# A change to a kernel

A Trainium2 kernel in raw Bass. Each change is traced through the code before it is run; then its result is given, and at the end why.

## The inputs

From the reference program:

~~~python
kernel_name = 'mk_gnn_preln_d1_gnn_r32_4bff94'
_drawn_inputs = setup_inputs
def setup_inputs(seed: int=0):
    np.random.seed(seed)
    _w = jnp.asarray
    def _rec_inputs():
        import jax
        import jax.numpy as jnp
        _gk = jax.random.key(seed)
        x = -1.686e-05 + 1 * jax.random.normal(jax.random.fold_in(_gk, 1), (3125, 160), jnp.float32)
        _s = jax.random.randint(jax.random.fold_in(_gk, 2), (25000,), 0, 3125, jnp.int32)
        _d = jax.random.randint(jax.random.fold_in(_gk, 3), (25000,), 0, 3125, jnp.int32)
        _loop = jnp.arange(3125, dtype=jnp.int32)
        src = jnp.concatenate([_s, _d, _loop])
        dst = jnp.concatenate([_d, _s, _loop])
        _o = jnp.argsort(dst, stable=True)
        src = src[_o]
        dst = dst[_o]
        edge_attr_4 = -0.000107899 + 1.00008 * jax.random.normal(jax.random.fold_in(_gk, 11), (53125, 4), jnp.float32)
        edge_attr_8 = jax.random.uniform(jax.random.fold_in(_gk, 12), (53125, 8), jnp.float32, 0.0, 1)
        return (x, src, dst, edge_attr_4, edge_attr_8)
    x, src, dst, edge_attr_4, edge_attr_8 = _rec_inputs()
    def _L0_gnn_setup():
        import jax, jax.numpy as jnp
        import numpy as np
        N = 50000
        E = 25000
        MUL0 = 64
        MUL1 = 32
        NB = 8
        HID = 64
        WNUM = MUL0 + MUL0 + MUL1 + MUL1
        D_IN = MUL0 + 3 * MUL1
        AVG_DEG = E / N
        key = jax.random.key(seed)
        ks = jax.random.split(key, 16)
        p = lambda i, s: jax.random.normal(ks[i], s, jnp.float32)
        return {'node_features': p(0, (N, D_IN)), 'edge_sh': p(1, (E, 4)), 'edge_embed': jax.random.uniform(ks[2], (E, NB), jnp.float32), 'W1_s': p(3, (MUL0, MUL0)), 'W1_v': p(4, (MUL1, MUL1)), 'fc_w1': p(5, (NB, HID)), 'fc_b1': jnp.zeros((HID,), jnp.float32), 'fc_w2': p(6, (HID, WNUM)) * 0.1, 'fc_b2': jnp.zeros((WNUM,), jnp.float32), 'W2_s': p(7, (96, 96)), 'W2_v': p(8, (96, MUL1)), 'Wsc_s': p(9, (MUL0, 96)), 'Wsc_v': p(10, (MUL1, MUL1)), 'edge_index': jax.random.randint(ks[11], (2, E), 0, N)}
    _L0_gnn_all = _L0_gnn_setup()
    _L0_gnn_in = {k: v for k, v in _L0_gnn_all.items() if k in ('W1_s', 'W1_v', 'fc_w1', 'fc_b1', 'fc_w2', 'fc_b2', 'W2_s', 'W2_v', 'Wsc_s', 'Wsc_v')}
    del _L0_gnn_all
    return {'x': x, 'src': src, 'dst': dst, 'edge_attr_4': edge_attr_4, 'edge_attr_8': edge_attr_8, 'L0_gnn_W1_s': _L0_gnn_in['W1_s'], 'L0_gnn_W1_v': _L0_gnn_in['W1_v'], 'L0_gnn_fc_w1': _L0_gnn_in['fc_w1'], 'L0_gnn_fc_b1': _L0_gnn_in['fc_b1'], 'L0_gnn_fc_w2': _L0_gnn_in['fc_w2'], 'L0_gnn_fc_b2': _L0_gnn_in['fc_b2'], 'L0_gnn_W2_s': _L0_gnn_in['W2_s'], 'L0_gnn_W2_v': _L0_gnn_in['W2_v'], 'L0_gnn_Wsc_s': _L0_gnn_in['Wsc_s'], 'L0_gnn_Wsc_v': _L0_gnn_in['Wsc_v']}
def setup_inputs(seed=0):
    import zlib
    import numpy as np
    out = dict(_drawn_inputs(seed))
    spreads = {'L0_gnn_fc_b1': (0.0, 0.1), 'L0_gnn_fc_b2': (0.0, 0.1)}
    factors = {}
    for name, (base, spread) in spreads.items():
        noise = np.random.default_rng([zlib.crc32(name.encode()), seed]).standard_normal(out[name].shape)
        drawn = base * np.exp(spread * noise) if base else spread * noise
        out[name] = jnp.asarray(drawn.astype(out[name].dtype))
    for name, factor in factors.items():
        out[name] = (out[name] * factor).astype(out[name].dtype)
    return out
~~~

## The kernel

This version passes the check below.

~~~python
from contextlib import ExitStack
import concourse.bass as bass
from concourse import mybir
F32 = mybir.dt.float32
F32R = mybir.dt.float32r
BF16 = mybir.dt.bfloat16
I32 = mybir.dt.int32
ALU = mybir.AluOpType
ACT = mybir.ActivationFunctionType
AX = mybir.AxisListType
N = 3125
E = 53125
D = 160
S0, V0, NC = 64, 32, 3
VD = V0 * NC
NB, HID, WN = 8, 64, 192
TE = 128
QT = 4
NQ = -(-E // (TE * QT))
NT = NQ * QT
EP = NT * TE
SLOTS = 4
NI = NQ // SLOTS
WIN = 16
AC = 4
ES = 3
EW = EP * NB // 128
NTN = 125
NN = N // NTN
EPS = 1e-5
WARM = 11
assert NI * SLOTS == NQ and NN * NTN == N
def build(nc, x, src_t, dst_t, dst_q, sh_t, emb_t, w1s, w1v, fc1, fb1, fc2, fb2, w2s, w2v, wscs, wscv, out):
    ctx = ExitStack()
    with ctx:
        def sb(name, shape, dt=F32):
            return ctx.enter_context(nc.sbuf_tensor(name, shape, dt))
        def sem(name):
            return ctx.enter_context(nc.semaphore(name))
        x_sb = sb("x_sb", [NTN, NN, D])
        h_sb = sb("h_sb", [NTN, NN, D])
        hT1 = sb("hT1", [128, NN, NTN])
        hT2 = sb("hT2", [V0, NN, NTN])
        ident = sb("ident", [128, 128])
        wt1 = sb("wt1", [128, D])
        wt2 = sb("wt2", [V0, V0])
        wsc1 = sb("wsc1", [128, WN])
        wsc2 = sb("wsc2", [V0, V0])
        wo0 = sb("wo0", [128, 160])
        wo1 = sb("wo1", [128, WN])
        wo2 = sb("wo2", [128, V0])
        fc1_in = sb("fc1_in", [NB, HID])
        fc1_hi = sb("fc1_hi", [NB, HID], F32R)
        fc1_lo = sb("fc1_lo", [NB, HID], F32R)
        fc1_sb = sb("fc1_sb", [2 * ES * NB, 128], F32R)
        fb1_sb = sb("fb1_sb", [128, 1])
        fc2_sb = sb("fc2_sb", [128, WN])
        fb2_row = sb("fb2_row", [1, WN])
        fb2_parts = sb("fb2_parts", [1, 3, WN], BF16)
        fb2_sb = sb("fb2_sb", [128, WN], BF16)
        ones = sb("ones", [128, 128], BF16)
        src_sb = sb("src_sb", [128, NT + QT], I32)
        dstrel = sb("dstrel", [128, NT + QT])
        sh_sb = sb("sh_sb", [128, NT + QT, 4])
        iota = sb("iota", [128, WIN, 4])
        base = sb("base", [1, NT])
        base_i = sb("base_i", [1, NT], I32)
        widest_i = sb("widest_i", [1, 1], I32)
        agg = sb("agg", [128, (N + WIN) * AC])
        ps = ctx.enter_context(nc.psum_tensor("ps", [128, 8, 512], F32))
        table = nc.dram_tensor("table", [N, D], F32, kind="Internal").ap()
        emb_d = nc.dram_tensor("emb_d", [ES, 128, EW], F32, kind="Internal").ap()
        dmin_d = nc.dram_tensor("dmin_d", [NQ, QT], F32, kind="Internal").ap()
        spread_d = nc.dram_tensor("spread_d", [NQ, QT], F32, kind="Internal").ap()
        agg_v = agg[:, 0:N * AC].rearrange("p (n c) -> p n c", c=AC)
        xv = x.rearrange("(t p) d -> p t d", p=NTN)
        outv = out.rearrange("(t p) d -> t p d", p=NTN)
        def vec(ap):
            return ap.rearrange("p (m c) -> p c m", c=NC)
        tmp = ctx.enter_context(ExitStack())
        def sbt(name, shape, dt=F32):
            return tmp.enter_context(nc.sbuf_tensor(name, shape, dt))
        stats = sbt("stats", [NTN, NN, 6])
        meanvar = sbt("meanvar", [NTN, NN, 2])
        rstd = sbt("rstd", [NTN, NN])
        nmr = sbt("nmr", [NTN, NN])
        eps = sbt("eps", [NTN, 1])
        tab = sbt("tab", [NTN, 5, D])
        dst_sb = sbt("dst_sb", [128, NT], I32)
        minb = sbt("minb", [128, NT])
        dq = sbt("dq", [NQ, QT, TE], I32)
        dmin = sbt("dmin", [NQ, QT])
        dmax = sbt("dmax", [NQ, QT])
        spread = sbt("spread", [NQ, QT])
        spreadrow = sbt("spreadrow", [1, NT])
        widest = sbt("widest", [1, 1])
        e_in = sbt("e_in", [128, EW])
        e_hi = sbt("e_hi", [128, EW], F32R)
        e_lo = sbt("e_lo", [128, EW], F32R)
        s_x, s_emb0, s_idx, s_dq, s_w, s_zero = (sem("s_" + n) for n in ("x", "emb0", "idx", "dq", "w", "zero"))
        s_eps, s_ident, s_iota, s_ones = (sem("s_" + n) for n in ("eps", "ident", "iota", "ones"))
        s_stat, s_std, s_rstd, s_h, s_hT, s_hTsb = (sem("s_" + n) for n in ("stat", "std", "rstd", "h", "hT", "hTsb"))
        s_tabps, s_tabsb, s_scaled, s_dve = (sem("s_" + n) for n in ("tabps", "tabsb", "scaled", "dve"))
        s_tabw = [sem(f"s_tabw{i}") for i in range(5)]
        s_mm, s_mmout, s_mmb, s_mmrow, s_spread = (sem("s_" + n) for n in ("mm", "mmout", "mmb", "mmrow", "spread"))
        s_ein, s_esplit, s_eout, s_fin, s_fsplit, s_fput = (
            sem("s_" + n) for n in ("ein", "esplit", "eout", "fin", "fsplit", "fput"))
        wloads = [
            (wt1[0:S0, 0:S0], w1s), (wt1[64:96, 64:96], w1v), (wt1[96:128, 96:128], w1v), (wt2[:, :], w1v),
            (wsc1[0:S0, 0:96], wscs), (wsc1[64:96, 96:128], wscv), (wsc1[96:128, 128:160], wscv), (wsc2[:, :], wscv),
            (wo0[0:64, 0:96], w2s[0:S0, :]), (wo0[64:96, 96:128], w2v[S0:96, :]), (wo0[96:128, 128:160], w2v[S0:96, :]),
            (wo1[0:32, 160:192], w2v[S0:96, :]), (wo1[32:64, 0:96], w2s[S0:96, :]), (wo1[64:128, 96:128], w2v[0:S0, :]),
            (wo2[64:128, :], w2v[0:S0, :]),
            (fb1_sb[0:HID, :], fb1), (fb1_sb[HID:128, :], fb1), (fc2_sb[0:HID, :], fc2), (fc2_sb[HID:128, :], fc2),
        ]
        with nc.Block() as block:
            @block.sync
            def _(sp):
                sp.dma_start(x_sb[:, 0:NN, :], xv).then_inc(s_x, 16)
                sp.dma_start(fc1_in[:, :], fc1).then_inc(s_fin, 16)
                sp.dma_start(fb2_row[:, :], fb2).then_inc(s_fin, 16)
                sp.dma_start(e_in[:, :], emb_t.rearrange("k (a n) -> (k a) n", n=EW)).then_inc(s_ein, 16)
                sp.wait_ge(s_zero, 1)
                for dst, w in wloads:
                    sp.dma_start(dst, w).then_inc(s_w, 16)
                sp.wait_ge(s_fsplit, 1)
                for half in range(2):
                    for part, w in enumerate((fc1_hi, fc1_hi, fc1_lo)):
                        row = (half * ES + part) * NB
                        sp.dma_start(fc1_sb[row:row + NB, half * HID:(half + 1) * HID].bitcast(F32),
                                     w[:, :].bitcast(F32)).then_inc(s_fput, 16)
                    for part in range(3):
                        row = 64 * half + part
                        sp.dma_start(fb2_sb[row:row + 1, :], fb2_parts[:, part, :]).then_inc(s_fput, 16)
                sp.wait_ge(s_esplit, 2)
                for part, e in enumerate((e_hi, e_lo, e_hi)):
                    sp.dma_start(emb_d[part], e[:, :].bitcast(F32)).then_inc(s_eout, 16)
                for t in range(NN):
                    sp.wait_ge(s_tabsb, t + 1)
                    sp.dma_start(table[t * NTN:(t + 1) * NTN, :], tab[:, t % 5, :]).then_inc(s_tabw[t % 5], 16)
                for i in range(5):
                    sp.wait_ge(s_tabw[i], 16 * 5)
                sp.wait_ge(s_fput, 16 * 12)
                sp.wait_ge(s_eout, 16 * ES)
            @block.gpsimd
            def _(pool):
                nc.gpsimd.memset(ident[:, :], 0.0).then_inc(s_ident, 1)
                pool.wait_ge(s_ident, 1)
                nc.gpsimd.affine_select(out=ident[:, :], in_=ident[:, :], compare_op=ALU.not_equal, fill=1.0, base=0,
                                        pattern=[[-1, 128]], channel_multiplier=1).then_inc(s_ident, 1)
                nc.gpsimd.iota(iota[:, :, :], pattern=[[1, WIN], [0, 4]], base=0, channel_multiplier=0,
                               allow_small_or_imprecise_dtypes=True).then_inc(s_iota, 1)
                nc.gpsimd.memset(ones[:, :], 1.0)
                nc.gpsimd.memset(src_sb[:, NT:], 0)
                pool.wait_ge(s_ein, 16)
                nc.gpsimd.tensor_copy(e_hi[:, :], e_in[:, :]).then_inc(s_esplit, 1)
                pool.wait_ge(s_esplit, 1)
                nc.gpsimd.tensor_tensor(e_lo[:, :], e_in[:, :], e_hi[:, :].bitcast(F32), ALU.subtract).then_inc(s_esplit, 1)
                nc.gpsimd.memset(agg[:, :], 0.0).then_inc(s_ones, 1)
                pool.wait_ge(s_iota, 1)
                pool.wait_ge(s_ones, 1)
            @block.scalar
            def _(act):
                def table_rows(t):
                    act.wait_ge(s_tabps, t + 1)
                    if t >= 5:
                        act.wait_ge(s_tabw[t % 5], 16 * (t // 5))
                    nc.scalar.copy(tab[:, t % 5, :], ps[0:NTN, 4 + t % 2, 0:D]).then_inc(s_tabsb, 1)
                act.dma_start(dq[:, :, :], dst_q).then_inc(s_dq, 16)
                act.dma_start(src_sb[:, 0:NT], src_t).then_inc(s_idx, 16)
                act.dma_start(dst_sb[:, :], dst_t).then_inc(s_idx, 16)
                act.dma_start(sh_sb[:, :, :], sh_t).then_inc(s_idx, 16)
                act.wait_ge(s_mm, 1)
                act.dma_start(dmin_d, dmin[:, :]).then_inc(s_mmout, 16)
                act.dma_start(spread_d, spread[:, :]).then_inc(s_mmout, 16)
                act.wait_ge(s_mmout, 32)
                flat = dmin_d.rearrange("q t -> (q t)").unsqueeze(0)
                act.dma_start(minb[:, :], flat.broadcast_to([128, NT])).then_inc(s_mmb, 16)
                act.dma_start(base[:, :], flat).then_inc(s_mmb, 16)
                act.dma_start(spreadrow[:, :], spread_d.rearrange("q t -> (q t)").unsqueeze(0)).then_inc(s_mmb, 16)
                act.wait_ge(s_eps, 1)
                for t in range(NN):
                    if t % 5 == 0:
                        act.wait_ge(s_stat, t // 5 + 1)
                        nc.scalar.activation(rstd[:, t:t + 5], meanvar[:, t:t + 5, 1], ACT.Sqrt,
                                             bias=eps[:, 0:1]).then_inc(s_std, 1)
                        act.wait_ge(s_rstd, t // 5 + 1)
                    r, m = rstd[:, t:t + 1], nmr[:, t:t + 1]
                    nc.scalar.activation(h_sb[:, t, 0:S0], x_sb[:, t, 0:S0], ACT.Relu, bias=m, scale=r)
                    nc.scalar.activation(h_sb[:, t, S0:D].rearrange("p (c m) -> p c m", c=NC), vec(x_sb[:, t, S0:D]),
                                         ACT.Relu, bias=m, scale=r).then_inc(s_h, 1)
                    if t >= 5:
                        table_rows(t - 5)
                for t in range(NN - 5, NN):
                    table_rows(t)
            @block.vector
            def _(dve):
                def h_columns(t):
                    dve.wait_ge(s_hT, t + 1)
                    nc.vector.tensor_copy(hT1[:, t, :], ps[:, t % 2, 0:NTN])
                    nc.vector.tensor_copy(hT2[:, t, :], ps[0:V0, 2 + t % 2, 0:NTN]).then_inc(s_hTsb, 1)
                chain = [0]
                def link(ins):
                    chain[0] += 1
                    ins.then_inc(s_dve, 1)
                    dve.wait_ge(s_dve, chain[0])
                nc.vector.memset(wt1[:, :], 0.0)
                nc.vector.memset(wsc1[:, :], 0.0)
                nc.vector.memset(wo0[:, :], 0.0)
                nc.vector.memset(wo1[:, :], 0.0)
                nc.vector.memset(fc1_sb[:, :].bitcast(F32), 0.0)
                nc.vector.memset(fb2_sb[:, :], 0.0)
                nc.vector.memset(eps[:, :], EPS).then_inc(s_eps, 1)
                nc.vector.memset(wo2[:, :], 0.0)
                nc.vector.memset(dstrel[:, NT:], 0.0).then_inc(s_zero, 1)
                dve.wait_ge(s_dq, 16)
                nc.vector.tensor_reduce(dmin[:, :], dq[:, :, :], AX.X, ALU.min)
                link(nc.vector.tensor_reduce(dmax[:, :], dq[:, :, :], AX.X, ALU.max))
                nc.vector.tensor_tensor(spread[:, :], dmax[:, :], dmin[:, :], ALU.subtract).then_inc(s_mm, 1)
                dve.wait_ge(s_fin, 32)
                link(nc.vector.tensor_copy(fc1_hi[:, :], fc1_in[:, :]))
                nc.vector.tensor_tensor(fc1_lo[:, :], fc1_in[:, :], fc1_hi[:, :].bitcast(F32), ALU.subtract)
                for part in range(3):
                    link(nc.vector.tensor_copy(fb2_parts[:, part, :], fb2_row[:, :]))
                    if part < 2:
                        link(nc.vector.tensor_tensor(fb2_row[:, :], fb2_row[:, :], fb2_parts[:, part, :], ALU.subtract))
                nc.vector.memset(eps[:, :], EPS).then_inc(s_fsplit, 1)
                dve.wait_ge(s_x, 16)
                for g in range(NN // 5):
                    sl = slice(5 * g, 5 * g + 5)
                    for t in range(5 * g, 5 * g + 5):
                        ins = nc.vector.bn_stats(stats[:, t, :], x_sb[:, t, :])
                    link(ins)
                    for t in range(5 * g, 5 * g + 5):
                        ins = nc.vector.bn_aggr(meanvar[:, t, :], stats[:, t, :])
                    ins.then_inc(s_stat, 1)
                    dve.wait_ge(s_std, g + 1)
                    link(nc.vector.reciprocal(rstd[:, sl], rstd[:, sl]))
                    nc.vector.scalar_tensor_tensor(nmr[:, sl], meanvar[:, sl, 0], -1.0, rstd[:, sl],
                                                   ALU.mult, ALU.mult).then_inc(s_rstd, 1)
                    if g == 0:
                        dve.wait_ge(s_w, 16 * len(wloads))
                        a, b = S0 ** -0.5, V0 ** -0.5
                        c = (2.0 / 96.0) ** 0.5
                        for ap, k in ((wt1[0:64, :], a), (wt1[64:128, :], b), (wt2[:, :], b), (wsc1[0:64, :], a),
                                      (wsc1[64:128, :], b), (wsc2[:, :], b), (wo0[:, :], c), (wo1[:, 96:192], c),
                                      (wo1[:, 0:96], c * 3.0 ** -0.5), (wo2[:, :], c)):
                            ins = nc.vector.tensor_scalar_mul(ap, ap, k)
                        ins.then_inc(s_scaled, 1)
                    if g >= 1:
                        for t in range(5 * g - 5, 5 * g):
                            h_columns(t)
                for t in range(NN - 5, NN):
                    h_columns(t)
                dve.wait_ge(s_idx, 48)
                dve.wait_ge(s_mmb, 48)
                link(nc.vector.scalar_tensor_tensor(dstrel[:, 0:NT], dst_sb[:, :], float(WIN), minb[:, :],
                                                    ALU.add, ALU.subtract))
                nc.vector.tensor_scalar_add(base[:, :], base[:, :], -float(WIN))
                link(nc.vector.tensor_reduce(widest[:, :], spreadrow[:, :], AX.X, ALU.max))
                nc.vector.tensor_scalar_add(widest_i[:, :], widest[:, :], 1.0).then_inc(s_spread, 1)
                dve.wait_ge(s_spread, 1)
            @block.tensor
            def _(pe):
                pe.wait_ge(s_ident, 2)
                for t in range(NN + 1):
                    if t < NN:
                        pe.wait_ge(s_h, t + 1)
                        if t >= 2:
                            pe.wait_ge(s_hTsb, t - 1)
                        nc.tensor.transpose(ps[:, t % 2, 0:NTN], h_sb[:, t, 0:128], ident[0:NTN, 0:NTN])
                        nc.tensor.transpose(ps[0:V0, 2 + t % 2, 0:NTN], h_sb[:, t, 128:D],
                                            ident[0:NTN, 0:NTN]).then_inc(s_hT, 1)
                    if t >= 1:
                        u = t - 1
                        if u == 0:
                            pe.wait_ge(s_scaled, 1)
                        pe.wait_ge(s_hTsb, u + 1)
                        if u >= 2:
                            pe.wait_ge(s_tabsb, u - 1)
                        nc.tensor.matmul(ps[0:NTN, 4 + u % 2, 0:128], hT1[:, u, :], wt1[:, 0:128],
                                         start=True, stop=True)
                        nc.tensor.matmul(ps[0:NTN, 4 + u % 2, 128:D], hT2[:, u, :], wt2[:, :],
                                         start=True, stop=True).then_inc(s_tabps, 1)
        tmp.close()
        idx = sb("idx", [128, SLOTS, QT], I32)
        gath = sb("gath", [128, SLOTS, QT, D])
        emb = sb("emb", [2 * ES * NB, SLOTS, 2 * TE], F32R)
        hid = sb("hid", [128, 2, 2 * TE])
        P = sb("P", [128, 2, QT, 2 * D])
        S = sb("S", [128, 2, QT, WIN, 4])
        act_o = sb("act_o", [NTN, 4, 96])
        res = sb("res", [NTN, 4, D])
        emb_rows = emb_d.rearrange("s (k a) n -> (s k) (a n)", k=NB)
        p_emb = [sem(f"p_emb{u}") for u in range(SLOTS)]
        p_gath = [sem(f"p_gath{u}") for u in range(SLOTS)]
        p_idx, p_hidps, p_hid, p_w, p_prod, p_S, p_out, p_agg, p_win = (
            sem("p_" + n) for n in ("idx", "hidps", "hid", "w", "prod", "S", "out", "agg", "win"))
        pass_sems = p_emb + p_gath + [p_idx, p_hidps, p_hid, p_w, p_prod, p_S, p_out, p_agg, p_win]
        def hid_ps(u):
            return ps[:, u % 2, 0:2 * TE]
        def w_ps(u):
            return ps[:, 2 + 2 * (u % 2):4 + 2 * (u % 2), :].rearrange("p b (j w) -> p (b j) w", j=2)
        def out_ps(u):
            return ps[:, 6 + u % 2, 0:QT * WIN * AC].rearrange("p (j n c) -> p j n c", j=QT, c=AC)
        end = nc.values_load(widest_i[0:1, 0:1], min_val=1, max_val=N,
                             skip_runtime_bounds_check_because="dst lies in [0, N)")
        def passes():
            with nc.Block() as block:
                @block.sync
                def _(sp):
                    def step(i, u):
                        q = i * SLOTS + u
                        if not (isinstance(i, int) and i == 0):
                            sp.wait_ge(p_hidps, q - SLOTS + 1)
                        for half in range(2):
                            sp.dma_start(emb[half * ES * NB:(half + 1) * ES * NB, u, :].bitcast(F32),
                                         emb_rows[:, bass.ds(q * (QT * TE) + half * 2 * TE, 2 * TE)]).then_inc(p_emb[u], 16)
                    for u in range(SLOTS):
                        step(0, u)
                    with sp.Fori(1, NI) as i:
                        for u in range(SLOTS):
                            step(i, u)
                @block.gpsimd
                def _(pool):
                    def step(i, u):
                        q = i * SLOTS + u
                        if not (isinstance(i, int) and q < SLOTS - 1):
                            pool.wait_ge(p_prod, q - SLOTS + 2)
                        nc.gpsimd.tensor_copy(idx[:, (u + 1) % SLOTS, :],
                                              src_sb[:, bass.ds(q * QT + QT, QT)]).then_inc(p_idx, 1)
                        pool.wait_ge(p_idx, q + 1)
                        nc.gpsimd.nop(nofuse=True)
                        for j in range(QT):
                            nc.gpsimd.indirect_dma_start(
                                gath[:, u, j, :], None, table,
                                bass.IndirectOffsetOnAxis(ap=idx[:, u, j:j + 1], axis=0)).then_inc(p_gath[u], 16)
                    nc.gpsimd.tensor_copy(idx[:, 0, :], src_sb[:, 0:QT]).then_inc(p_idx, 1)
                    for u in range(SLOTS):
                        step(0, u)
                    with pool.Fori(1, NI) as i:
                        for u in range(SLOTS):
                            step(i, u)
                @block.scalar
                def _(act):
                    def step(i, u):
                        q = i * SLOTS + u
                        act.wait_ge(p_hidps, q + 1)
                        if not (isinstance(i, int) and q < 2):
                            act.wait_ge(p_w, q - 1)
                        nc.scalar.activation(hid[:, u % 2, :], hid_ps(u), ACT.Silu, bias=fb1_sb[:, 0:1]).then_inc(p_hid, 1)
                    for u in range(SLOTS):
                        step(0, u)
                    with act.Fori(1, NI) as i:
                        for u in range(SLOTS):
                            step(i, u)
                @block.vector
                def _(dve):
                    nc.vector.memset(ps[:, 6:8, 0:QT * WIN * AC], 0.0)
                    nc.vector.tensor_scalar_add(dstrel[:, 0:NT], dstrel[:, 0:NT], -float(WIN))
                    nc.vector.tensor_scalar(base[:, :], base[:, :], float(WIN), float(N - 1),
                                            ALU.add, ALU.min).then_inc(p_win, 1)
                    dve.wait_ge(p_win, 1)
                    nc.vector.tensor_scalar_mul(base_i[:, :], base[:, :], float(AC)).then_inc(p_win, 1)
                    dve.wait_ge(p_win, 2)
                    def selector(q, u, j):
                        t = q * QT + j
                        return nc.vector.scalar_tensor_tensor(
                            S[:, u % 2, j, :, :], iota[:, :, :], dstrel[:, bass.ds(t, 1)],
                            sh_sb[:, bass.ds(t, 1), :].broadcast_to([128, WIN, 4]), ALU.is_equal, ALU.mult)
                    def products(i, q, u):
                        dve.wait_ge(p_gath[u], (i + 1) * (16 * QT))
                        dve.wait_ge(p_w, q + 1)
                        w, g = w_ps(u), gath[:, u, :, :]
                        xs = g[:, :, 0:S0].unsqueeze(2).broadcast_to([128, QT, 2, S0])
                        xvec = g[:, :, S0:D].rearrange("p j (c m) -> p j c m", c=NC)
                        pu = P[:, u % 2, :, :]
                        nc.vector.tensor_tensor(pu[:, :, 0:128].rearrange("p j (a m) -> p j a m", a=2),
                                                w[:, :, 0:128].rearrange("p j (a m) -> p j a m", a=2), xs, ALU.mult)
                        for a in range(2):
                            lo = 128 + VD * a
                            wv = w[:, :, 128 + V0 * a:128 + V0 * (a + 1)].unsqueeze(2).broadcast_to([128, QT, NC, V0])
                            ins = nc.vector.tensor_tensor(
                                pu[:, :, lo:lo + VD].rearrange("p j (c m) -> p j c m", c=NC), wv, xvec, ALU.mult)
                        ins.then_inc(p_prod, 1)
                    def add_windows(q, u, more=True):
                        _, cols = nc.values_load_multi_w_load_instructions(
                            base_i[0:1, bass.ds(q * QT, QT)], engines=[mybir.EngineType.DVE], min_val=0,
                            max_val=(N - 1) * AC, skip_runtime_bounds_check_because="base is clamped to [0, N)")
                        dve.wait_ge(p_out, q + 1)
                        for j in range(QT):
                            if more:
                                selector(q + 2, u, j).then_inc(p_S, 1)
                            if not (isinstance(q, int) and q == 0 and j == 0):
                                dve.wait_ge(p_agg, q * QT + j)
                            a = agg[:, bass.ds(cols[j], WIN * AC)]
                            nc.vector.tensor_tensor(a, ps[:, 6 + u % 2, j * WIN * AC:(j + 1) * WIN * AC], a,
                                                    ALU.add).then_inc(p_agg, 1)
                    def step(i, u):
                        q = i * SLOTS + u
                        if isinstance(i, int) and u < 2:
                            for j in range(QT):
                                selector(q, u, j).then_inc(p_S, 1)
                        else:
                            add_windows(q - 2, u)
                        products(i, q, u)
                    for u in range(SLOTS):
                        step(0, u)
                    with dve.Fori(1, NI) as i:
                        for u in range(SLOTS):
                            step(i, u)
                    add_windows(NQ - 2, 0, more=False)
                    add_windows(NQ - 1, 1, more=False)
                    dve.wait_ge(p_agg, NT)
                @block.tensor
                def _(pe):
                    def hidden(i, q, u):
                        pe.wait_ge(p_emb[u], (i + 1) * 32)
                        if not (isinstance(q, int) and q < 2):
                            pe.wait_ge(p_hid, q - 1)
                        nc.tensor.matmul(hid_ps(u), fc1_sb[:, :], emb[:, u, :], start=True,
                                         stop=True).then_inc(p_hidps, 1)
                    def weights(q, u):
                        if not (isinstance(q, int) and q < 2):
                            pe.wait_ge(p_prod, q - 1)
                        order = [(0, 0), (1, 0), (0, 1), (1, 1)]
                        for half, k in order:
                            r = slice(64 * half, 64 * half + 64)
                            nc.tensor.matmul(w_ps(u)[:, 2 * half + k, 0:WN], ones[r, :], fb2_sb[r, :],
                                             start=True, stop=False)
                            if half + k == 0:
                                pe.wait_ge(p_hid, q + 1)
                            ins = nc.tensor.matmul(w_ps(u)[:, 2 * half + k, 0:WN], hid[r, u % 2, k * TE:(k + 1) * TE],
                                                   fc2_sb[r, :], start=False, stop=True)
                        ins.then_inc(p_w, 1)
                    def put(oj, b, c, n, w, sj):
                        nc.tensor.matmul(oj[32 * b:32 * b + 32, :, c:c + n], w, sj[:, :, c:c + n],
                                         start=True, stop=True, tile_position=(0, 32 * b))
                    def scatter(q, u):
                        pe.wait_ge(p_prod, q + 1)
                        pe.wait_ge(p_S, q * QT + QT)
                        if not (isinstance(q, int) and q < 2):
                            pe.wait_ge(p_agg, q * QT - QT)
                        for j in range(QT):
                            pj, sj, oj = P[:, u % 2, j, :], S[:, u % 2, j, :, :], out_ps(u)[:, j, :, :]
                            vs, vv = pj[:, 128:128 + VD], pj[:, 128 + VD:128 + 2 * VD]
                            for b in range(2):
                                put(oj, b, 0, 1, pj[:, 32 * b:32 * b + 32], sj)
                            for b in range(2, 4):
                                put(oj, b, 1, 3, pj[:, 32 * b:32 * b + 32], sj)
                            for b in (2, 3):
                                put(oj, b, 0, 1, vs[:, 32 * (b - 2):32 * (b - 1)], sj)
                            nc.tensor.matmul(oj[0:32, :, 1], vs[:, 64:96], sj[:, :, 0], start=True, stop=True,
                                             tile_position=(0, 0))
                            for c in range(NC):
                                ins = nc.tensor.matmul(oj[32:64, :, 1], vv[:, V0 * c:V0 * (c + 1)], sj[:, :, 1 + c],
                                                       start=(c == 0), stop=(c == NC - 1), tile_position=(0, 32))
                        ins.then_inc(p_out, 1)
                    def step(i, u):
                        q = i * SLOTS + u
                        first = isinstance(i, int) and i == 0
                        hidden(i, q, u)
                        if not (first and u < 1):
                            weights(q - 1, u - 1)
                        if not (first and u < 2):
                            scatter(q - 2, u)
                    for _ in range(WARM):
                        nc.tensor.matmul(w_ps(0)[:, 0, 0:WN], fc2_sb[:, 0:128], fc2_sb[:, :], start=True, stop=True)
                    for u in range(SLOTS):
                        step(0, u)
                    with pe.Fori(1, NI) as i:
                        for u in range(SLOTS):
                            step(i, u)
                    weights(NQ - 1, SLOTS - 1)
                    scatter(NQ - 2, 0)
                    scatter(NQ - 1, 1)
            nums = [s.num for s in pass_sems]
            assert max(nums) - min(nums) + 1 == len(nums)
            nc.gpsimd.sem_clear(range(min(nums), max(nums) + 1))
            nc.all_engine_barrier()
        with nc.Fori(0, end, WIN):
            passes()
        e_ps, e_act, e_sum, e_xh, e_gate = (sem("e_" + n) for n in ("ps", "act", "sum", "xh", "gate"))
        e_out = [sem(f"e_out{i}") for i in range(4)]
        def o_ps(t):
            return ps[0:NTN, t % 4, 0:WN]
        with nc.Block() as block:
            @block.tensor
            def _(pe):
                for t in range(NN):
                    if t >= 4:
                        pe.wait_ge(e_gate, t - 3)
                    a = agg_v[:, t * NTN:(t + 1) * NTN, :]
                    o = o_ps(t)
                    nc.tensor.matmul(o, hT1[:, t, :], wsc1[:, :], start=True, stop=False)
                    nc.tensor.matmul(o[:, 160:192], hT2[:, t, :], wsc2[:, :], start=False, stop=False)
                    nc.tensor.matmul(o, a[:, :, 1], wo1[:, :], start=False, stop=False)
                    nc.tensor.matmul(o[:, 0:160], a[:, :, 0], wo0[:, :], start=False, stop=False)
                    nc.tensor.matmul(o[:, 128:160], a[:, :, 2], wo2[:, :], start=False, stop=False)
                    ins = nc.tensor.matmul(o[:, 160:192], a[:, :, 3], wo2[:, :], start=False, stop=True)
                    ins.then_inc(e_ps, 1)
            @block.scalar
            def _(act):
                for t in range(NN):
                    act.wait_ge(e_ps, t + 1)
                    if t >= 4:
                        act.wait_ge(e_sum, t - 3)
                    nc.scalar.activation(act_o[:, t % 4, :], o_ps(t)[:, 0:96], ACT.Silu).then_inc(e_act, 1)
            @block.gpsimd
            def _(pool):
                for g in range(NN // 5):
                    sl = slice(5 * g, 5 * g + 5)
                    nc.gpsimd.tensor_tensor(x_sb[:, sl, 0:S0], x_sb[:, sl, 0:S0], h_sb[:, sl, 0:S0], ALU.add)
                    xo = x_sb[:, sl, S0:D].rearrange("p t (m c) -> p t m c", c=NC)
                    ho = h_sb[:, sl, S0:D].rearrange("p t (c m) -> p t m c", c=NC)
                    nc.gpsimd.tensor_tensor(xo, xo, ho, ALU.add).then_inc(e_xh, 1)
            @block.vector
            def _(dve):
                for t in range(NN):
                    r = res[:, t % 4, :]
                    dve.wait_ge(e_act, t + 1)
                    if t >= 4:
                        dve.wait_ge(e_out[t % 4], 16 * (t // 4))
                    g = act_o[:, t % 4, S0:96].unsqueeze(1).broadcast_to([NTN, NC, V0])
                    v = o_ps(t)[:, 96:192].rearrange("p (c m) -> p c m", c=NC)
                    nc.vector.tensor_tensor(vec(r[:, S0:D]), v, g, ALU.mult).then_inc(e_gate, 1)
                    dve.wait_ge(e_xh, t // 5 + 1)
                    nc.vector.tensor_tensor(r[:, 0:S0], act_o[:, t % 4, 0:S0], x_sb[:, t, 0:S0], ALU.add)
                    dve.wait_ge(e_gate, t + 1)
                    nc.vector.tensor_tensor(r[:, S0:D], r[:, S0:D], x_sb[:, t, S0:D], ALU.add).then_inc(e_sum, 1)
            @block.sync
            def _(sp):
                for t in range(NN):
                    sp.wait_ge(e_sum, t + 1)
                    sp.dma_start(outv[t], res[:, t % 4, :]).then_inc(e_out[t % 4], 16)
                for i in range(4):
                    sp.wait_ge(e_out[i], 16 * len(range(i, NN, 4)))
def kernel(**inputs):
    import numpy as np
    import concourse.bacc as bacc
    from concourse.bass_utils import run_bass_kernel_spmd as run
    a = {k: np.asarray(v) for k, v in inputs.items()}
    pad = EP - E
    src = np.pad(a["src"], (0, pad), mode="edge")
    dst = np.pad(a["dst"], (0, pad), mode="edge")
    sh = np.pad(a["edge_attr_4"], ((0, pad + QT * TE), (0, 0)))
    emb = np.pad(a["edge_attr_8"], ((0, pad), (0, 0)))
    p = "L0_gnn_"
    arrays = {
        "x": a["x"],
        "src_t": src.reshape(NT, TE).T,
        "dst_t": dst.reshape(NT, TE).T,
        "dst_q": dst.reshape(NQ, QT, TE),
        "sh_t": sh.reshape(NT + QT, TE, 4).transpose(1, 0, 2),
        "emb_t": emb.T,
        "w1s": a[p + "W1_s"], "w1v": a[p + "W1_v"],
        "fc1": a[p + "fc_w1"], "fb1": a[p + "fc_b1"][:, None],
        "fc2": a[p + "fc_w2"], "fb2": a[p + "fc_b2"][None, :],
        "w2s": a[p + "W2_s"], "w2v": a[p + "W2_v"],
        "wscs": a[p + "Wsc_s"], "wscv": a[p + "Wsc_v"],
    }
    arrays = {k: np.ascontiguousarray(v) for k, v in arrays.items()}
    nc = bacc.Bacc("TRN2", target_bir_lowering=False, num_devices=1)
    aps = [nc.dram_tensor(k, v.shape, mybir.dt.from_np(v.dtype), kind="ExternalInput").ap() for k, v in arrays.items()]
    o = nc.dram_tensor("out", (N, D), F32, kind="ExternalOutput").ap()
    build(nc, *aps, o)
    r = run(nc, [arrays], core_ids=[0])
    return r.results[0]["out"]
~~~

## The check

Each version is built for the chip and then run in the instruction-level simulator with its race detector on. The run must end, and the outputs must be finite and agree with the reference within bounds. A version can fail by a data race, a semaphore race, a deadlock, NaN or inf, wrong values, a read of memory that it has not written, or a refusal by the build. The simulator fills memory that was never written with NaN and refuses most reads of bytes that still belong to an earlier tile. The race detector takes semaphore waits and drains, with what follows from them, as order. Queue order serves between TensorE's matmuls and transposes, except in the row-tile case below; on another engine it does not order a compute instruction's write after an earlier compute instruction's read, whatever the distance. It also counts as data races, when nothing orders them, two engines on one PSUM bank and 32-partition quadrant, reads included; two matmuls from different row tiles of one tiling mode into one bank and quadrant; and two Pool instructions in which different Q7 cores both read or both write the same 16 partitions, the cores being counted from each operand's start partition. A wait on an engine's compute instruction covers its earlier compute instructions. Most reads of SBUF or PSUM bytes last written under another tensor's name are refused, padding included.

## Change 1, to the kernel above

~~~diff
--- before.py
+++ after.py
@@ -52,13 +52,9 @@
         fc1_in = sb("fc1_in", [NB, HID])
         fc1_hi = sb("fc1_hi", [NB, HID], F32R)
         fc1_lo = sb("fc1_lo", [NB, HID], F32R)
-        fc1_sb = sb("fc1_sb", [2 * ES * NB, 128], F32R)
-        fb1_sb = sb("fb1_sb", [128, 1])
+        fc1_sb = sb("fc1_sb", [ES * NB, HID], F32R)
+        fb1_sb = sb("fb1_sb", [HID, 1])
         fc2_sb = sb("fc2_sb", [128, WN])
-        fb2_row = sb("fb2_row", [1, WN])
-        fb2_parts = sb("fb2_parts", [1, 3, WN], BF16)
-        fb2_sb = sb("fb2_sb", [128, WN], BF16)
-        ones = sb("ones", [128, 128], BF16)
         src_sb = sb("src_sb", [128, NT + QT], I32)
         dstrel = sb("dstrel", [128, NT + QT])
         sh_sb = sb("sh_sb", [128, NT + QT, 4])
@@ -77,6 +73,7 @@
         outv = out.rearrange("(t p) d -> t p d", p=NTN)
         def vec(ap):
             return ap.rearrange("p (m c) -> p c m", c=NC)
+        hid = sb("hid", [128, 2, QT * TE])
         tmp = ctx.enter_context(ExitStack())
         def sbt(name, shape, dt=F32):
             return tmp.enter_context(nc.sbuf_tensor(name, shape, dt))
@@ -111,27 +108,21 @@
             (wo0[0:64, 0:96], w2s[0:S0, :]), (wo0[64:96, 96:128], w2v[S0:96, :]), (wo0[96:128, 128:160], w2v[S0:96, :]),
             (wo1[0:32, 160:192], w2v[S0:96, :]), (wo1[32:64, 0:96], w2s[S0:96, :]), (wo1[64:128, 96:128], w2v[0:S0, :]),
             (wo2[64:128, :], w2v[0:S0, :]),
-            (fb1_sb[0:HID, :], fb1), (fb1_sb[HID:128, :], fb1), (fc2_sb[0:HID, :], fc2), (fc2_sb[HID:128, :], fc2),
+            (fb1_sb[:, :], fb1), (fc2_sb[0:HID, :], fc2), (fc2_sb[HID:HID + 1, :], fb2),
         ]
         with nc.Block() as block:
             @block.sync
             def _(sp):
                 sp.dma_start(x_sb[:, 0:NN, :], xv).then_inc(s_x, 16)
                 sp.dma_start(fc1_in[:, :], fc1).then_inc(s_fin, 16)
-                sp.dma_start(fb2_row[:, :], fb2).then_inc(s_fin, 16)
                 sp.dma_start(e_in[:, :], emb_t.rearrange("k (a n) -> (k a) n", n=EW)).then_inc(s_ein, 16)
                 sp.wait_ge(s_zero, 1)
                 for dst, w in wloads:
                     sp.dma_start(dst, w).then_inc(s_w, 16)
                 sp.wait_ge(s_fsplit, 1)
-                for half in range(2):
-                    for part, w in enumerate((fc1_hi, fc1_hi, fc1_lo)):
-                        row = (half * ES + part) * NB
-                        sp.dma_start(fc1_sb[row:row + NB, half * HID:(half + 1) * HID].bitcast(F32),
-                                     w[:, :].bitcast(F32)).then_inc(s_fput, 16)
-                    for part in range(3):
-                        row = 64 * half + part
-                        sp.dma_start(fb2_sb[row:row + 1, :], fb2_parts[:, part, :]).then_inc(s_fput, 16)
+                for part, w in enumerate((fc1_hi, fc1_hi, fc1_lo)):
+                    sp.dma_start(fc1_sb[part * NB:(part + 1) * NB, :].bitcast(F32),
+                                 w[:, :].bitcast(F32)).then_inc(s_fput, 16)
                 sp.wait_ge(s_esplit, 2)
                 for part, e in enumerate((e_hi, e_lo, e_hi)):
                     sp.dma_start(emb_d[part], e[:, :].bitcast(F32)).then_inc(s_eout, 16)
@@ -140,7 +131,7 @@
                     sp.dma_start(table[t * NTN:(t + 1) * NTN, :], tab[:, t % 5, :]).then_inc(s_tabw[t % 5], 16)
                 for i in range(5):
                     sp.wait_ge(s_tabw[i], 16 * 5)
-                sp.wait_ge(s_fput, 16 * 12)
+                sp.wait_ge(s_fput, 16 * ES)
                 sp.wait_ge(s_eout, 16 * ES)
             @block.gpsimd
             def _(pool):
@@ -150,7 +141,6 @@
                                         pattern=[[-1, 128]], channel_multiplier=1).then_inc(s_ident, 1)
                 nc.gpsimd.iota(iota[:, :, :], pattern=[[1, WIN], [0, 4]], base=0, channel_multiplier=0,
                                allow_small_or_imprecise_dtypes=True).then_inc(s_iota, 1)
-                nc.gpsimd.memset(ones[:, :], 1.0)
                 nc.gpsimd.memset(src_sb[:, NT:], 0)
                 pool.wait_ge(s_ein, 16)
                 nc.gpsimd.tensor_copy(e_hi[:, :], e_in[:, :]).then_inc(s_esplit, 1)
@@ -208,8 +198,9 @@
                 nc.vector.memset(wsc1[:, :], 0.0)
                 nc.vector.memset(wo0[:, :], 0.0)
                 nc.vector.memset(wo1[:, :], 0.0)
-                nc.vector.memset(fc1_sb[:, :].bitcast(F32), 0.0)
-                nc.vector.memset(fb2_sb[:, :], 0.0)
+                nc.vector.memset(fc2_sb[:, :], 0.0)
+                link(nc.vector.memset(hid[HID:128, :, :], 0.0))
+                nc.vector.memset(hid[HID:HID + 1, :, :], 1.0)
                 nc.vector.memset(eps[:, :], EPS).then_inc(s_eps, 1)
                 nc.vector.memset(wo2[:, :], 0.0)
                 nc.vector.memset(dstrel[:, NT:], 0.0).then_inc(s_zero, 1)
@@ -217,14 +208,10 @@
                 nc.vector.tensor_reduce(dmin[:, :], dq[:, :, :], AX.X, ALU.min)
                 link(nc.vector.tensor_reduce(dmax[:, :], dq[:, :, :], AX.X, ALU.max))
                 nc.vector.tensor_tensor(spread[:, :], dmax[:, :], dmin[:, :], ALU.subtract).then_inc(s_mm, 1)
-                dve.wait_ge(s_fin, 32)
+                dve.wait_ge(s_fin, 16)
                 link(nc.vector.tensor_copy(fc1_hi[:, :], fc1_in[:, :]))
-                nc.vector.tensor_tensor(fc1_lo[:, :], fc1_in[:, :], fc1_hi[:, :].bitcast(F32), ALU.subtract)
-                for part in range(3):
-                    link(nc.vector.tensor_copy(fb2_parts[:, part, :], fb2_row[:, :]))
-                    if part < 2:
-                        link(nc.vector.tensor_tensor(fb2_row[:, :], fb2_row[:, :], fb2_parts[:, part, :], ALU.subtract))
-                nc.vector.memset(eps[:, :], EPS).then_inc(s_fsplit, 1)
+                nc.vector.tensor_tensor(fc1_lo[:, :], fc1_in[:, :], fc1_hi[:, :].bitcast(F32),
+                                        ALU.subtract).then_inc(s_fsplit, 1)
                 dve.wait_ge(s_x, 16)
                 for g in range(NN // 5):
                     sl = slice(5 * g, 5 * g + 5)
@@ -285,8 +272,7 @@
         tmp.close()
         idx = sb("idx", [128, SLOTS, QT], I32)
         gath = sb("gath", [128, SLOTS, QT, D])
-        emb = sb("emb", [2 * ES * NB, SLOTS, 2 * TE], F32R)
-        hid = sb("hid", [128, 2, 2 * TE])
+        emb = sb("emb", [ES * NB, SLOTS, QT * TE], F32R)
         P = sb("P", [128, 2, QT, 2 * D])
         S = sb("S", [128, 2, QT, WIN, 4])
         act_o = sb("act_o", [NTN, 4, 96])
@@ -298,7 +284,7 @@
             sem("p_" + n) for n in ("idx", "hidps", "hid", "w", "prod", "S", "out", "agg", "win"))
         pass_sems = p_emb + p_gath + [p_idx, p_hidps, p_hid, p_w, p_prod, p_S, p_out, p_agg, p_win]
         def hid_ps(u):
-            return ps[:, u % 2, 0:2 * TE]
+            return ps[0:HID, u % 2, :]
         def w_ps(u):
             return ps[:, 2 + 2 * (u % 2):4 + 2 * (u % 2), :].rearrange("p b (j w) -> p (b j) w", j=2)
         def out_ps(u):
@@ -313,9 +299,8 @@
                         q = i * SLOTS + u
                         if not (isinstance(i, int) and i == 0):
                             sp.wait_ge(p_hidps, q - SLOTS + 1)
-                        for half in range(2):
-                            sp.dma_start(emb[half * ES * NB:(half + 1) * ES * NB, u, :].bitcast(F32),
-                                         emb_rows[:, bass.ds(q * (QT * TE) + half * 2 * TE, 2 * TE)]).then_inc(p_emb[u], 16)
+                        sp.dma_start(emb[:, u, :].bitcast(F32),
+                                     emb_rows[:, bass.ds(q * (QT * TE), QT * TE)]).then_inc(p_emb[u], 16)
                     for u in range(SLOTS):
                         step(0, u)
                     with sp.Fori(1, NI) as i:
@@ -348,7 +333,7 @@
                         act.wait_ge(p_hidps, q + 1)
                         if not (isinstance(i, int) and q < 2):
                             act.wait_ge(p_w, q - 1)
-                        nc.scalar.activation(hid[:, u % 2, :], hid_ps(u), ACT.Silu, bias=fb1_sb[:, 0:1]).then_inc(p_hid, 1)
+                        nc.scalar.activation(hid[0:HID, u % 2, :], hid_ps(u), ACT.Silu, bias=fb1_sb[:, 0:1]).then_inc(p_hid, 1)
                     for u in range(SLOTS):
                         step(0, u)
                     with act.Fori(1, NI) as i:
@@ -415,23 +400,18 @@
                 @block.tensor
                 def _(pe):
                     def hidden(i, q, u):
-                        pe.wait_ge(p_emb[u], (i + 1) * 32)
+                        pe.wait_ge(p_emb[u], (i + 1) * 16)
                         if not (isinstance(q, int) and q < 2):
                             pe.wait_ge(p_hid, q - 1)
                         nc.tensor.matmul(hid_ps(u), fc1_sb[:, :], emb[:, u, :], start=True,
                                          stop=True).then_inc(p_hidps, 1)
                     def weights(q, u):
+                        pe.wait_ge(p_hid, q + 1)
                         if not (isinstance(q, int) and q < 2):
                             pe.wait_ge(p_prod, q - 1)
-                        order = [(0, 0), (1, 0), (0, 1), (1, 1)]
-                        for half, k in order:
-                            r = slice(64 * half, 64 * half + 64)
-                            nc.tensor.matmul(w_ps(u)[:, 2 * half + k, 0:WN], ones[r, :], fb2_sb[r, :],
-                                             start=True, stop=False)
-                            if half + k == 0:
-                                pe.wait_ge(p_hid, q + 1)
-                            ins = nc.tensor.matmul(w_ps(u)[:, 2 * half + k, 0:WN], hid[r, u % 2, k * TE:(k + 1) * TE],
-                                                   fc2_sb[r, :], start=False, stop=True)
+                        for j in range(QT):
+                            ins = nc.tensor.matmul(w_ps(u)[:, j, 0:WN], hid[:, u % 2, j * TE:(j + 1) * TE],
+                                                   fc2_sb[:, :], start=True, stop=True)
                         ins.then_inc(p_w, 1)
                     def put(oj, b, c, n, w, sj):
                         nc.tensor.matmul(oj[32 * b:32 * b + 32, :, c:c + n], w, sj[:, :, c:c + n],
~~~

### Trace

1. The diff, hunk by hunk.
   - `fc1_sb` becomes [24, 64] F32R and `fb1_sb` [64, 1]. `fb2_row`, `fb2_parts`, `fb2_sb` and `ones` are removed.
   - `hid` becomes [128, 2, 512] and is allocated before `tmp`.
   - `wloads` has one `fb1` load, one `fc2` load into rows 0-63, and `fb2` into row 64 of `fc2_sb`.
   - Sync block: the `fb2_row` load is gone, three `fc1_sb` DMAs remain, and the `s_fput` wait is 16 * ES.
   - Pool: the `ones` memset is gone.
   - Vector: memsets of `fc2_sb`, `hid[64:128]` (linked) and `hid[64:65]` are added. `s_fin` is awaited at 16, `s_fsplit` moves to the `fc1_lo` subtract, and the bias split and second `eps` memset go.
   - `emb` becomes [24, 4, 512], and `hid_ps` becomes `ps[0:HID, u % 2, :]`.
   - Passes: one emb DMA per step, ACT writes `hid[0:HID]`, the `p_emb` wait counts 16, and `weights` is four K=128 matmuls with the `p_hid` wait first.

2. Constants. NQ = ceil(53125/512) = 104, NT = 416, EP = 53248, NI = 26 and EW = 3328.

3. Space. Kept tensors: `x_sb` and `h_sb` 32000, `hT1` and `hT2` 25000, `ident` 512. The weights `wt*`, `wsc*` and `wo*` take 3200, the fc1 four 1024, `fb1_sb` 4 and `fc2_sb` 768. `src_sb` and `dstrel` take 3360, `sh_sb` 6720, `iota` 256, the base pair and `widest_i` 3332, `agg` 50256 and `hid` 4096: about 130.5 KB. The `tmp` set is about 51 KB, of which 39936 is the `e_*` trio, giving about 182 KB. The pass set is about 35 KB (`gath` 10240, `P` 10240, `emb` 8192 and others), giving about 165 KB. Both are far under the roughly 208 KiB that the Trainium skill's SBUF page gives as usable, so this closes.

4. Does any byte of `fc1_sb` stay unwritten now that its memset is gone? The DMAs fill rows 0-7, 8-15 and 16-23, each over all 64 columns, so the whole [24, 64] tensor is written. They follow `sp.wait_ge(s_fsplit, 1)`. That increment sits on the `fc1_lo` subtract, which comes after the linked `fc1_hi` copy, so both sources have landed. `s_fput` reaches 3 * 16 = 48 = 16 * ES. `s_fin` now has a single DMA, matching the wait at 16.

5. Who writes `fc2_sb`? The DVE memset covers all 128 rows. The loads into rows 0-63 and row 64 wait for `s_zero`, incremented by the later `dstrel` memset on the same engine, and that wait covers earlier DVE instructions. `fb2` is [1, 192], equal to the row. `dve.wait_ge(s_w, 16 * len(wloads))` follows the shorter list by itself. Rows 65-127 stay zero.

6. Who writes `hid`? `link(nc.vector.memset(hid[HID:128, :, :], 0.0))` makes DVE wait before `hid[HID:HID + 1]` is set to 1.0, so that write-after-write is ordered. Starts at partition 64 are quadrant aligned. `link` counts itself in `chain`, so later `s_dve` targets shift consistently. Could `tmp.close()` hand these bytes to another tensor? `hid` is entered in `ctx` before `tmp` exists, so it lies outside the released region. Across passes ACT writes only `hid[0:HID]`, so row 64 stays one and the rows below it stay zero. The contraction is silu·fc2 + 1·fb2 + 0·0, with no NaN source.

7. `eps` and `s_eps`: the first memset still increments before ACT uses `eps`. Removing the second memset removes only a write. On Pool, `s_ones` is incremented by the `agg` memset, so its wait still completes without the `ones` tensor.

8. emb stream. Step q = 0 loads columns 0-511, q = 50 loads 25600-26111, and q = 103 loads 52736-53247, the last column of EP. Shapes agree at [24, 512]. Each slot gets one DMA per i, so `p_emb[u]` is 16 at i = 0, 208 at i = 12 and 416 at i = 25, and the wait is (i + 1) * 16. Could an early completion of a later DMA fill the count? The next DMA of a slot waits `p_hidps >= q - 3`, so the matmul of q - 4 has finished and with it the previous count. This also closes the write-after-read on `emb`.

9. Hidden matmul. The stationary operand is [24, 64], the moving operand [24, 512], and the output [64, 512] fp32 is exactly one 2 KiB bank, 0 or 1. Both operands are F32R with K = 24 from partition 0. The output's column count is 512, within the bank rule on the Trainium skill's PSUM page. The stacked terms hi·e_hi + hi·e_lo + lo·e_hi keep the old pairing. Overwriting the bank waits `p_hid >= q - 1`, so ACT of q - 2 has finished reading. Only `hidden` writes banks 0 and 1 in this phase, so no second row tile meets it there.

10. ACT. Input [64, 512], output `hid[0:64, u % 2, :]`, bias [64, 1] all agree. Before overwriting, it waits `p_w >= q - 1`, so weights(q - 2), the last reader of that slot, are done.

11. Weights. q = 0 waits `p_hid >= 1`; q = 2 waits `p_hid >= 3` and `p_prod >= 1`; q = 103 waits 104 and 102. For u - 1 = -1 in the loop, `w_ps(-1)` and `hid[:, 1]` use parity 1, correct for q - 1 odd. Each j takes 128 columns of 512 and writes 192 columns at offset 0 or 256 of banks 2-3 or 4-5. Does `start=True` for j = 1 damage j = 0 in the same bank? It clears only written bits, and j = 0 is already a complete single-matmul group, so its data remains. Edge order is preserved: the old 2 * half + k equals j.

12. Is there a cycle with the `p_hid` wait moved earlier? In step q PE issues hidden(q), then weights(q - 1), which needs ACT q - 1. ACT q - 1 needs `p_hidps >= q` and `p_w >= q - 2`, both from earlier PE work. The `p_prod >= q - 2` wait needs products(q - 3), whose weights came earlier and whose gathers run ahead. The DVE's window work for that step needs scatter(q - 5), also earlier. No cycle forms.

13. WARM reads `fc2_sb[:, 0:128]` and all of `fc2_sb`, fully initialised by step 5, into bank 2. weights(0) follows on the same engine with the full row tile, so queue order serves.

14. Weighing. No check produced a fault. The riskiest new access is the K=128 read of `hid` rows 64-127, which ACT never writes; the linked memset in persistent allocation, `link(nc.vector.memset(hid[HID:128, :, :], 0.0))`, followed by the ones row and the block end, closes it. The remaining doubt is a builder rule on the smaller F32R matmul, on which nothing printed suggests a refusal. The version is expected to pass.

Verdict before the run: it passes the check (chance of passing: 93 in 100).

### Result

The version passed the check.

## Why change 1 passed

A near version failed with a data race:

~~~text
RaceCondition: Serialization hazard (Pool instruction with Q7 core 4 writing SBUF partitions 64-79 then Pool instruction with Q7 core 0 writing SBUF partitions 64-79): the earlier instruction is Pool instruction #8 and engine Pool is only synchronized with Pool instructions through #5 when the current instruction issues; two Q7 cores both reading, or both writing, the same 16 SBUF partitions at the same time can corrupt data and hang the Pool engine (seen on trn2 hardware). Make the Pool engine wait for the earlier instruction's completion before it issues the current one.
Earlier instruction:
[cut]
~~~

From that version to this one:

~~~diff
--- before.py
+++ after.py
@@ -142,7 +142,4 @@
                 nc.gpsimd.iota(iota[:, :, :], pattern=[[1, WIN], [0, 4]], base=0, channel_multiplier=0,
                                allow_small_or_imprecise_dtypes=True).then_inc(s_iota, 1)
-                nc.gpsimd.memset(hid[HID:128, :, :], 0.0).then_inc(s_iota, 1)
-                pool.wait_ge(s_iota, 2)
-                nc.gpsimd.memset(hid[HID:HID + 1, :, :], 1.0)
                 nc.gpsimd.memset(src_sb[:, NT:], 0)
                 pool.wait_ge(s_ein, 16)
@@ -203,4 +200,6 @@
                 nc.vector.memset(wo1[:, :], 0.0)
                 nc.vector.memset(fc2_sb[:, :], 0.0)
+                link(nc.vector.memset(hid[HID:128, :, :], 0.0))
+                nc.vector.memset(hid[HID:HID + 1, :, :], 1.0)
                 nc.vector.memset(eps[:, :], EPS).then_inc(s_eps, 1)
                 nc.vector.memset(wo2[:, :], 0.0)
~~~

The padding rows of `hid` are the place where this could most easily have broken. ACT writes only `hid[0:HID]`, while `weights` reads all 128 partitions. `link(nc.vector.memset(hid[HID:128, :, :], 0.0))`, followed by the ones memset, fills the rest on the Vector engine. The link orders the two overlapping writes, and `hid` is allocated before `tmp`.

The near version put both memsets on Pool, directly behind the iota. A Pool operand's cores are counted from its start partition. In an instruction over 128 partitions from 0, core 4 writes partitions 64-79; in `hid[HID:128, :, :]`, which starts at 64, core 0 writes them. The earlier instruction is cut from the message, so the pair is only likely: the iota, or the `affine_select`, then the zero memset. The near version's `pool.wait_ge(s_iota, 2)` came after that memset, too late to separate them.

The rule comes from the message, which says that the fault was seen on trn2 hardware. The Vector engine has no Q7 cores, so the move removes the pair. The remaining Pool writes in that block all start at partition 0, so each core keeps its own partitions.

The trace in hindsight. The forecast was right. Step 6 decided it: zero rows, ones row, the link between them, and storage outside `tmp`. Steps 8 to 12 closed the reshaped emb stream and the waits; their counts recompute (208 at i = 12, 416 at i = 25, and 104 and 102 for q = 103). The space sums of step 3 also recompute, at about 130.5, 182 and 165 KB. The trace did not weigh the engine choice for the memset starting at partition 64, which the near version's failure turned on. The pass settles step 14's doubt about a build refusal of the smaller F32R matmul; it shows nothing about the chip.

To carry over. When a change adds a fill that starts above partition 0, check which engine issues it: on Pool, count the Q7 cores from the start partition and look for a wait before it that covers neighbouring Pool instructions starting elsewhere.
